# A change to a kernel

A Trainium2 kernel in Tile for eight cores. Each change is traced through the code before it is run; then its result is given, and at the end why.

## The inputs

From the reference program:

~~~python
kernel_name = 'mk_sandwich_d1_jaxref_r4_d56d23'
~~~

The reference program's inputs, by name, type and shape, before any split over the cores:

~~~text
L0_attn_x: bfloat16 [4, 1024, 512]
L0_attn_Wq: bfloat16 [512, 512]
L0_attn_Wk: bfloat16 [512, 128]
L0_attn_Wv: bfloat16 [512, 128]
L0_attn_Wo: bfloat16 [512, 512]
L0_ffn_gate_w: bfloat16 [64, 512]
L0_ffn_gate_up_proj: bfloat16 [64, 512, 384]
L0_ffn_down_proj: bfloat16 [64, 192, 512]
L0_ffn_shared_gate_w: bfloat16 [384, 512]
L0_ffn_shared_up_w: bfloat16 [384, 512]
L0_ffn_shared_down_w: bfloat16 [512, 384]
~~~

## The kernel

This version passes the check below. Parts that the changes do not touch are left out, as marked.

~~~python
import numpy as np
import concourse.bass as bass
import concourse.tile as tile
from concourse import mybir
from concourse.kernels.custom_comms.mesh import tile_mesh_allgather_device, tile_mesh_alltoall_device
G = [list(range(8))]
W8 = ("core_a", "core_b", "hbm")
BF = mybir.dt.bfloat16
F32 = mybir.dt.float32
I32 = mybir.dt.int32
U32 = mybir.dt.uint32
ALU = mybir.AluOpType
ACTF = mybir.ActivationFunctionType
AX = mybir.AxisListType
NB, S, D, E, CAP, I_, SI = 4, 1024, 512, 64, 128, 192, 384
T = NB * S
MAX_SCORE = 60.0
EPS = 1e-5
def input_shard_spec():
    return {
        "L0_attn_x": (None, W8, None),
        "L0_attn_Wq": (None, W8),
        "L0_attn_Wk": (None, W8),
        "L0_attn_Wv": (None, W8),
        "L0_ffn_gate_up_proj": (W8, None, None),
        "L0_ffn_down_proj": (W8, None, None),
    }
def _tables():
    import ml_dtypes
    bf = ml_dtypes.bfloat16
    inv = 1.0 / 10000.0 ** (np.arange(8, dtype=np.float32) / 8)
    fr = np.outer(np.arange(S, dtype=np.float32), inv)
    c, s = np.cos(fr), np.sin(fr)
    rope = np.zeros((128, S), np.float32)
    for h in range(4):
        for d in range(16):
            rope[32 * h + d] = c[:, d // 2]
            rope[32 * h + 16 + d] = (-1.0 if d % 2 == 0 else 1.0) * s[:, d // 2]
    ident = np.eye(128, dtype=np.float32)
    tri = (np.arange(128)[:, None] <= np.arange(128)[None, :]).astype(np.float32)
    rep = np.zeros((128, 128), np.float32)
    for r in range(32):
        for cc in range(128):
            rep[r, cc] = 1.0 if r % 16 == cc % 16 else 0.0
    selb = np.zeros((128, 8, 128), np.float32)
    for e in range(8):
        for a in range(16):
            for b in range(8):
                selb[e * 16 + a, b, 8 * a + b] = 1.0
    diag = np.zeros((128, 8, 8), np.float32)
    for e in range(8):
        diag[e * 16:(e + 1) * 16, e, :] = 1.0
    iota16 = np.tile(np.arange(16, dtype=np.float32)[None], (128, 1))
    hsel = (np.arange(128)[:, None] // 32 == np.arange(4)[None, :]).astype(np.float32)
    lt8 = np.tile((np.arange(8)[None, :] < np.arange(8)[:, None]).astype(np.float32).reshape(1, 64), (128, 1))
    iota1 = np.tile(np.arange(128, dtype=np.float32)[None] + 1, (128, 1))
    big = np.concatenate([ident, tri, rep, hsel, selb.reshape(128, -1), diag.reshape(128, -1), iota16, lt8, iota1],
                         1).astype(bf)
    small = np.zeros((128, 40), np.float32)
    small[:, 0] = np.arange(128)
    small[:, 1] = T + 128 + np.arange(128)
    small[:, 8:40] = (np.arange(32) + 1)[None]
    return rope.astype(bf), big, small
def kernel(tc: tile.TileContext, ins: dict, outs: list) -> None:
    nc = tc.nc
    x, wq, wk, wv = (ins["L0_attn_" + k] for k in ("x", "Wq", "Wk", "Wv"))
    wo = ins["L0_attn_Wo"]
    gw, gup, dwn = ins["L0_ffn_gate_w"], ins["L0_ffn_gate_up_proj"], ins["L0_ffn_down_proj"]
    sg, su, sd = ins["L0_ffn_shared_gate_w"], ins["L0_ffn_shared_up_w"], ins["L0_ffn_shared_down_w"]
    out = outs[0][:, :, :].rearrange("b (r p) d -> b p r d", p=128)
    rope_np, big_np, small_np = _tables()
    rope_d = nc.inline_tensor(rope_np, name="rope_tab")
    big_d = nc.inline_tensor(big_np, name="big_tab")
    small_d = nc.inline_tensor(small_np, name="small_tab")
    with (
        tc.sbuf_pool(name="const", bufs=1) as cp,
        tc.sbuf_pool(name="work", bufs=2) as wp,
        tc.sbuf_pool(name="ptile", bufs=5) as pp,
        tc.psum_pool(name="psS", bufs=2) as psS,
        tc.psum_pool(name="psA", bufs=1) as psA,
        tc.psum_pool(name="psM", bufs=3) as psM,
        tc.tile_pool(name="dram", bufs=1, space=bass.MemoryType.DRAM) as dp,
    ):
        xs = cp.tile([128, NB, D], BF, name="xs")
        xv = x[:, :, :].rearrange("b p d -> p b d")
        nc.sync.dma_start(out=xs[:, 0, :], in_=xv[:, 0, :])
        NCB = big_np.shape[1]
        big = cp.tile([128, NCB], BF, name="big")
        nc.scalar.dma_start(out=big[:, 0:388], in_=big_d[:, 0:388])
        wqs = cp.tile([128, 4, 64], BF, name="wqs")
        nc.scalar.dma_start(out=wqs[:], in_=wq[:, :].rearrange("(k p) c -> p k c", p=128))
        for b in range(1, NB):
            nc.sync.dma_start(out=xs[:, b, :], in_=xv[:, b, :])
        ident, tri, rep = big[:, 0:128], big[:, 128:256], big[0:32, 256:384]
        hsel = big[:, 384:388]
        selb = big[:, 388:388 + 1024].rearrange("p (b s) -> p b s", b=8)
        diag = big[:, 1412:1412 + 64]
        iota16 = big[:, 1476:1492]
        lt8 = big[:, 1492:1556].rearrange("p (e f) -> p e f", e=8)
        iota1 = big[:, 1556:1684]
        wks = cp.tile([128, 4, 16], BF, name="wks")
        nc.scalar.dma_start(out=wks[:], in_=wk[:, :].rearrange("(k p) c -> p k c", p=128))
        wb = cp.tile([128, 4, 48], BF, name="wb")
        nc.scalar.dma_start(out=wb[:, :, 32:48], in_=wv[:, :].rearrange("(k p) c -> p k c", p=128))
        rope = cp.tile([128, S], BF, name="rope")
        nc.scalar.dma_start(out=rope[:], in_=rope_d[:, :])
        ropk = cp.tile([48, S], BF, name="ropk")
        nc.scalar.dma_start(out=ropk[0:32, :], in_=rope_d[0:32, :])
        mhalf = cp.tile([128, 4], F32, name="mhalf")
        nc.gpsimd.memset(mhalf[:], -0.5)
        nc.vector.memset(ropk[32:48, :], 1.0)
        wa = cp.tile([128, 4, 4, 32], BF, name="wa")
        wqv = wqs[:].rearrange("p k (h d) -> p (k h) d", h=4)
        wav = wa[:].rearrange("p k h d -> p (k h) d")
        nc.gpsimd.tensor_copy(wav[:, :, 0:16], wqv)
# ... lines 116 to 120 left out
        xtab = dp.tile([T + 128, D], BF, name="xtab")
        ptab = dp.tile([T + 128, D], BF, name="ptab")
        def misc(shape, dt):
            return psM.tile(shape, dt, name="m", tag="m")
        def rstd(var, n, name):
            r = wp.tile([128, n], F32, name=name)
            ve = wp.tile([128, n], F32, name=name + "e")
            q = wp.tile([128, n], F32, name=name + "q")
            nc.vector.tensor_scalar(ve[:], var, EPS, None, ALU.add)
            nc.vector.tensor_scalar(q[:].bitcast(I32), ve[:].bitcast(I32), 1, None, ALU.arith_shift_right)
            nc.vector.tensor_scalar(r[:].bitcast(I32), q[:].bitcast(I32), -1, 0x5F3759DF, ALU.mult, ALU.add)
            for _ in range(3):
                nc.vector.tensor_tensor(q[:], r[:], r[:], ALU.mult)
                nc.vector.scalar_tensor_tensor(q[:], q[:], -0.5, ve[:], ALU.mult, ALU.mult)
                nc.vector.scalar_tensor_tensor(r[:], q[:], 1.5, r[:], ALU.add, ALU.mult)
            return r
        def lnstats(src, name):
            st = wp.tile([128, 6], F32, name=name + "s")
            nc.vector.bn_stats(st[:], src)
            mv = wp.tile([128, 2], F32, name=name + "mv")
            nc.vector.bn_aggr(mv[:], st[:])
            return mv, rstd(mv[:, 1:2], 1, name + "r")
        def transpose4(src, name, bufs=2):
            ps = misc([128, 4, 128], BF)
            for k in range(4):
                nc.tensor.transpose(ps[:, k, :], src[:, 128 * k:128 * k + 128], ident)
            o = wp.tile([128, 4, 128], BF, name=name, bufs=bufs)
            nc.vector.tensor_copy(o[:], ps[:])
            return o
        state = [dict() for _ in range(NB)]
        mv0 = cp.tile([128, NB, 2], F32, name="mv0")
        r0 = cp.tile([128, NB], F32, name="r0")
        ve0 = cp.tile([128, NB], F32, name="ve0")
        xTs = []
        for grp in ((0,), (1, 2, 3)):
            lo, hi = grp[0], grp[-1] + 1
            for b in grp:
                st6 = wp.tile([128, 6], F32, name="st6")
# ... lines 159 to 162 left out
            for b in grp:
                xn = wp.tile([128, D], BF, name="xn")
                nc.vector.tensor_scalar(xn[:], xs[:, b, :], mv0[:, b, 0:1], r0[:, b:b + 1], ALU.subtract, ALU.mult)
                xTs.append(transpose4(xn, "xT", bufs=4))
        for b in range(NB):
            xall = wp.tile([128, 8, 512], BF, name="xall", tag="b8", bufs=4)
# ... lines 169 to 172 left out
        small = cp.tile([128, 40], F32, name="small")
        wos = cp.tile([128, 4, D], BF, name="wos")
        gws = cp.tile([64, D], BF, name="gws")
        sgs = [pp.tile([128, D], BF, name=f"sg{c}", tag="xg", bufs=10) for c in range(3)]
        sus = [pp.tile([128, D], BF, name=f"su{c}", tag="xg", bufs=10) for c in range(3)]
        sds = [pp.tile([128, SI], BF, name=f"sd{c}", tag="xg", bufs=10) for c in range(4)]
        gus = cp.tile([128, 8, 4, SI], BF, name="gus")
        dns = cp.tile([96, 8, 2, D], BF, name="dns")
        zer = cp.tile([128, 1, D], BF, name="zer")
        ones = cp.tile([128, 128], BF, name="ones")
        nc.gpsimd.memset(ones[:], 1.0)
        nc.gpsimd.memset(zer[:], 0.0)
        vps = []
        for b in range(NB):
            vp = cp.tile([128, 8, 32], BF, name=f"vp{b}")
            nc.vector.memset(vp[:], 0.0)
            nc.vector.memset(vp[:, :, 16:17], 1.0)
            vps.append(vp)
        sentinel = dp.tile([128, 2], BF, name="sentinel")
        hold = nc.sync.dma_start(out=sentinel[:, :], in_=xl[:, 7, 0:2])
        with tc.issue_after(hold.ins):
            nc.sync.dma_start(out=big[:, 388:NCB], in_=big_d[:, 388:NCB])
            nc.sync.dma_start(out=small[:], in_=small_d[:, :])
            nc.sync.dma_start(out=gws[:], in_=gw[:, :])
            for k in range(4):
                nc.sync.dma_start(out=wos[:, k], in_=wo[128 * k:128 * k + 128, :])
            for c in range(3):
                nc.sync.dma_start(out=sgs[c][:], in_=sg[128 * c:128 * c + 128, :])
                nc.sync.dma_start(out=sus[c][:], in_=su[128 * c:128 * c + 128, :])
            for c in range(4):
                nc.sync.dma_start(out=sds[c][:], in_=sd[128 * c:128 * c + 128, :])
            for e in range(8):
                for k in range(4):
                    nc.sync.dma_start(out=gus[:, e, k], in_=gup[e, 128 * k:128 * k + 128, :])
                for k in range(2):
                    nc.sync.dma_start(out=dns[:, e, k], in_=dwn[e, 96 * k:96 * k + 96, :])
            nc.sync.dma_start(out=xtab[T:T + 128, :], in_=zer[:, 0, :])
            for i in range(12):
                nc.sync.dma_start(out=ptab[256 * i:256 * (i + 1), :].rearrange("(k p) d -> p k d", p=128),
                                  in_=zer[:].to_broadcast([128, 2, D]))
            nc.sync.dma_start(out=ptab[T:T + 128, :], in_=zer[:, 0, :])
        sgT = cp.tile([128, 4, SI], BF, name="sgT")
        suT = cp.tile([128, 4, SI], BF, name="suT")
        sdT = cp.tile([128, 3, D], BF, name="sdT")
        gwT = cp.tile([128, 4, E], BF, name="gwT")
        def wT_gate():
            ps = misc([128, 4, 64], BF)
            for k in range(4):
                nc.tensor.transpose(ps[:, k, :], gws[:, 128 * k:128 * k + 128], ident[0:64, 0:64])
            nc.vector.tensor_copy(gwT[:], ps[:])
        def wT_up(src, dst, k):
            ps = misc([128, 3, 128], BF)
            for c in range(3):
                nc.tensor.transpose(ps[:, c, :], src[c][:, 128 * k:128 * k + 128], ident)
            nc.vector.tensor_copy(dst[:, k, :], ps[:].rearrange("p c t -> p (c t)"))
        def wT_down(k):
            ps = misc([128, 4, 128], BF)
            for c in range(4):
                nc.tensor.transpose(ps[:, c, :], sds[c][:, 128 * k:128 * k + 128], ident)
            nc.vector.tensor_copy(sdT[:, k, :], ps[:].rearrange("p c t -> p (c t)"))
        def qkv_units(b):
            st = state[b]
            st["qp"] = wp.tile([128, S], BF, name="qp")
            st["kb"] = wp.tile([48, S], BF, name="kb")
            st["kp"] = wp.tile([128, S], BF, name="kp")
            st["km"] = wp.tile([128, 2], F32, name="km")
            def kv(n):
                xa = st["xall"][:].rearrange("p r (k t) -> p k r t", k=4)
                sl = slice(512 * n, 512 * n + 512)
                pb = misc([48, 512], F32)
                for k in range(4):
                    nc.tensor.matmul(pb[:].rearrange("p (r t) -> p r t", r=4), wb[:, k, :],
                                     xa[:, k, 4 * n:4 * n + 4, :], start=(k == 0), stop=(k == 3))
                nc.vector.tensor_tensor(st["kb"][:, sl], pb[:], ropk[:, sl], ALU.mult)
            def q(n):
                xa = st["xall"][:].rearrange("p r (k t) -> p k r t", k=4)
                sl = slice(512 * n, 512 * n + 512)
                ps = misc([128, 512], F32)
                for k in range(4):
                    nc.tensor.matmul(ps[:].rearrange("p (r t) -> p r t", r=4), wa[:, k].rearrange("p h d -> p (h d)"),
                                     xa[:, k, 4 * n:4 * n + 4, :], start=(k == 0), stop=(k == 3))
                nc.vector.tensor_tensor(st["qp"][:, sl], ps[:], rope[:, sl], ALU.mult)
            def krep(n):
                sl = slice(512 * n, 512 * n + 512)
                pk = misc([128, 512], F32)
                nc.tensor.matmul(pk[:], rep, st["kb"][0:32, sl], start=True, stop=True)
                nc.vector.tensor_scalar(st["kp"][:, sl], pk[:], 1.0, 0.0, ALU.mult, ALU.max,
                                        accum_out=st["km"][:, n:n + 1])
            def vrow(n):
                pv = misc([128, 4, 16], F32)
                for j in range(4):
                    jj = 4 * n + j
                    nc.tensor.matmul(pv[:, j, :], st["kb"][32:48, 128 * jj:128 * jj + 128], ident[32:48, 32:48],
                                     start=True, stop=True)
                nc.vector.tensor_copy(vps[b][:, 4 * n:4 * n + 4, 0:16], pv[:])
            def bound():
                qp, kp, km = st["qp"], st["kp"], st["km"]
                ex = wp.tile([128, 5], F32, name="exb")
                nc.vector.tensor_scalar(qp[:], qp[:], 1.0, 0.0, ALU.mult, ALU.max, accum_out=ex[:, 0:1])
                nc.vector.tensor_scalar(qp[:], qp[:], 1.0, 0.0, ALU.mult, ALU.min, accum_out=ex[:, 1:2])
                nc.vector.tensor_scalar(kp[:], kp[:], 1.0, 0.0, ALU.mult, ALU.min, accum_out=ex[:, 2:3])
                nc.vector.scalar_tensor_tensor(ex[:, 3:4], ex[:, 1:2], -1.0, ex[:, 0:1], ALU.mult, ALU.max)
                nc.vector.tensor_tensor(km[:, 0:1], km[:, 0:1], km[:, 1:2], ALU.max)
                nc.vector.scalar_tensor_tensor(ex[:, 4:5], ex[:, 2:3], -1.0, km[:, 0:1], ALU.mult, ALU.max)
                bd = wp.tile([128, 1], BF, name="bd")
                nc.vector.tensor_tensor(bd[:], ex[:, 3:4], ex[:, 4:5], ALU.mult)
                st["bd"] = bd
            def flag():
                pf = misc([1, 4], F32)
                nc.tensor.matmul(pf[:], st["bd"][:], hsel, start=True, stop=True)
                fx = wp.tile([1, 1], F32, name="fx")
                nc.vector.tensor_reduce(fx[:], pf[:], AX.X, ALU.max)
                fl = wp.tile([1, 1], I32, name="fl")
                nc.vector.tensor_scalar(fl[:], fx[:], 4.0 * MAX_SCORE, None, ALU.is_gt)
                st["fl"] = fl
            return [(0, .85, .6, lambda: kv(0)), (.01, .85, .6, lambda: q(0)), (1, .45, .73, lambda: (krep(0), vrow(0))),
                    (.01, .85, .6, lambda: kv(1)), (.01, .85, .6, lambda: q(1)), (1, .45, .73, lambda: (krep(1), vrow(1))),
                    (.01, 0, .8, bound), (1, .1, .2, flag)]
        steps = []
        for b in range(NB):
            for J in range(2):
                js = [0, 1, 2, 3] if J == 0 else [4, 0, 5, 1, 6, 2, 7, 3]
                for n, j in enumerate(js):
                    steps.append((b, J, j, n == 0, n == len(js) - 1))
        accs = {}
        def s_exp(b, J, j, first, last):
            st = state[b]
            qp, kp = st["qp"], st["kp"]
            qo = 128 * max(0, j - 4 * J)
            pts = []
            for hp in range(2):
                sp = psS.tile([128, 2, 512], F32, name="sp", tag="sp")
                for hh in range(2):
                    h = 2 * hp + hh
                    hs = slice(32 * h, 32 * h + 32)
                    nc.tensor.matmul(sp[:, hh, qo:512], kp[hs, 128 * j:128 * j + 128],
                                     qp[hs, 512 * J + qo:512 * J + 512], start=True, stop=True)
                pt = pp.tile([128, 2, 512], BF, name="pt", bufs=5)
                nc.scalar.activation(pt[:, :, qo:512], sp[:, :, qo:512], ACTF.Exp, scale=0.25)
                pts.append(pt)
            return pts, qo
        def mask_step(b, J, j, first, last, pts, qo):
            if j >= 4 * J:
                for pt in pts:
                    nc.vector.tensor_tensor(pt[:, :, qo:qo + 128], pt[:, :, qo:qo + 128],
                                            tri.unsqueeze(1).to_broadcast([128, 2, 128]), ALU.mult)
        def pv_step(b, J, j, first, last, pts, qo):
            if first:
                accs[(b, J)] = psA.tile([128, 512], F32, name="acc", tag="acc")
            acc = accs[(b, J)]
            for h in range(4):
                nc.tensor.matmul(acc[32 * h:32 * h + 32, qo:512], vps[b][:, j, :], pts[h // 2][:, h % 2, qo:512],
                                 start=first, stop=last, skip_group_check=True)
            if last:
                asb = wp.tile([128, 512], BF, name="asb")
                nc.vector.tensor_copy(asb[:], acc[:])
                state[b]["asb"] = asb
        def exact_attention(b):
            st = state[b]
            qp, kp, on = st["qp"], st["kp"], st["on"]
            fl = nc.values_load(st["fl"][0:1, 0:1], min_val=0, max_val=1)
            with tc.If(fl > 0):
                sc = wp.tile([128, 2, 1024], F32, name="sc", tag="b8", bufs=4)
                pb = wp.tile([128, 4, 1024], BF, name="pb", tag="b8", bufs=4)
                ssb, kcol = sc[:, 0], sc[:, 1]
                prob, pT, bias = pb[:, 0], pb[:, 1].rearrange("p (j q) -> p j q", j=8), pb[:, 2]
                qi = wp.tile([128, 1], F32, name="qi", bufs=1)
                nc.gpsimd.iota(kcol, [[1, 1024]], base=0, channel_multiplier=0, allow_small_or_imprecise_dtypes=True)
                nc.gpsimd.iota(qi[:], [[1, 1]], base=0, channel_multiplier=1, allow_small_or_imprecise_dtypes=True)
                with tc.For_i(0, 8) as i:
                    nc.vector.tensor_scalar(bias, kcol, qi[:], -1.0e30, ALU.is_gt, ALU.mult)
                    for h in range(4):
                        qh = pb[:, 3, 128 * h:128 * h + 128]
                        nc.vector.tensor_scalar(qh, qp[:, bass.ds(i * 128, 128)], hsel[:, h:h + 1], None, ALU.mult)
                        sp = psS.tile([128, 2, 512], F32, name="sx", tag="sp")
                        for n in range(2):
                            nc.tensor.matmul(sp[:, n, :], qh, kp[:, 512 * n:512 * n + 512], start=True, stop=True)
                        nc.vector.tensor_tensor(ssb, sp[:].rearrange("p n c -> p (n c)"), bias, ALU.add)
                        mx = wp.tile([128, 2], F32, name="mx", bufs=1)
                        nc.vector.tensor_reduce(mx[:, 0:1], ssb, AX.X, ALU.max)
                        nc.vector.tensor_scalar(mx[:, 1:2], mx[:, 0:1], -0.25, None, ALU.mult)
                        nc.scalar.activation(prob, ssb, ACTF.Exp, bias=mx[:, 1:2], scale=0.25)
                        tp = psS.tile([128, 8, 128], BF, name="tx", tag="sp")
                        for j in range(8):
                            nc.tensor.transpose(tp[:, j, :], prob[:, 128 * j:128 * j + 128], ident)
                        nc.vector.tensor_copy(pT, tp[:])
                        po = psS.tile([128, 32], F32, name="px", tag="sp")
                        for j in range(8):
                            nc.tensor.matmul(po[:], pT[:, j, :], vps[b][:, j, :], start=(j == 0), stop=(j == 7))
                        rx = wp.tile([128, 1], F32, name="rx", bufs=1)
                        nc.vector.reciprocal(rx[:], po[:, 16:17])
                        nc.vector.tensor_scalar(on[:, bass.ds(i, 1), h, :], po[:, 0:16].unsqueeze(1), rx[:], None, ALU.mult)
                    nc.vector.tensor_scalar(qi[:], qi[:], 128.0, None, ALU.add)
        def norm_out(b, J):
            st = state[b]
            if "on" not in st:
                st["on"] = wp.tile([128, 8, 4, 16], BF, name="on")
            on, asb = st["on"], st["asb"]
            ps = misc([128, 4, 4, 32], F32)
            for i in range(4):
                nc.tensor.matmul(ps[:, i].rearrange("p h d -> p (h d)"), asb[:, 128 * i:128 * i + 128], ident,
                                 start=True, stop=True)
            rc = wp.tile([128, 4, 4, 1], F32, name="rc")
            nc.vector.reciprocal(rc[:], ps[:, :, :, 16:17])
            nc.vector.tensor_tensor(on[:, 4 * J:4 * J + 4], ps[:, :, :, 0:16],
                                    rc[:].to_broadcast([128, 4, 4, 16]), ALU.mult)
            if J == 1:
                exact_attention(b)
                of = wp.tile([128, 8, 64], BF, name="of")
                tile_mesh_alltoall_device(tc, of[:], on[:].rearrange("p i h d -> p i (h d)"), replica_groups=G)
                st["of"] = of
        mws = cp.tile([128, NB, 8, 16], BF, name="mws")
        def post_units(b):
            st = state[b]
            def u1():
                st["oT"] = transpose4(st["of"][:].rearrange("p r f -> p (r f)"), "oT")
            def u2():
                ps = misc([128, 512], F32)
                for k in range(4):
                    nc.tensor.matmul(ps[:], st["oT"][:, k, :], wos[:, k, :], start=(k == 0), stop=(k == 3))
                st["mv"], st["r"] = lnstats(ps[:], "lna")
                st["y"] = ps
            def u3():
                z = cp.tile([128, D], F32, name=f"z{b}")
                nc.vector.scalar_tensor_tensor(z[:], st["y"][:], st["r"][:], xs[:, b, :], ALU.mult, ALU.add)
                st["z"] = z
                st["mv2"], st["r2"] = lnstats(z[:], "lnb")
                mr = cp.tile([128, 1], F32, name=f"mr{b}")
                nc.vector.tensor_tensor(mr[:], st["mv"][:, 0:1], st["r"][:], ALU.mult)
                st["mr"] = mr
            def u4():
                xn2 = wp.tile([128, D], BF, name="xn2")
                nc.vector.tensor_scalar(xn2[:], st["z"][:], st["mv2"][:, 0:1], st["r2"][:], ALU.subtract, ALU.mult)
                st["xn2"] = xn2
                if b == NB - 1:
                    st["xa"] = wp.tile([128, 8, D], BF, name="xa", tag="b8", bufs=4)
                    dst = st["xa"][:]
                else:
                    dst = xtab[S * b:S * b + S, :].rearrange("(r p) f -> p r f", p=128)
                tile_mesh_allgather_device(tc, dst, xn2[:], "R p f -> S p R f", replica_groups=G,
                                           stream="last" if b == NB - 1 else None)
            def u4b():
                st["x2T"] = transpose4(st["xn2"], "xT", bufs=4)
            def u5():
                pg = misc([128, E], F32)
                for k in range(4):
                    nc.tensor.matmul(pg[:], st["x2T"][:, k, :], gwT[:, k, :], start=(k == 0), stop=(k == 3))
                lg = wp.tile([128, E + 2], F32, name="lg")
                nc.vector.memset(lg[:, E:E + 2], -3.0e38)
                nc.vector.tensor_copy(lg[:, 0:E], pg[:])
                m8 = wp.tile([128, 8], F32, name="m8")
                nc.vector.max(m8[:], lg[:, 0:E])
                nm = wp.tile([128, 1], F32, name="nm")
                nc.vector.tensor_scalar(nm[:], m8[:, 0:1], -1.0, None, ALU.mult)
                nc.vector.memset(m8[:, 6:8], -3.0e38)
                lr = wp.tile([128, E + 2], F32, name="lr")
                nc.vector.match_replace(lr[:], m8[:], lg[:], 3.0e38)
                mw = wp.tile([128, 8, 16], BF, name="mw")
                lrv = lr[:, 0:E].rearrange("p (r e) -> p r e", r=8)
                nc.vector.tensor_scalar(mw[:, :, 0:8], lrv, 1.0e38, None, ALU.is_ge)
                ex = wp.tile([128, E], F32, name="ex")
                es = wp.tile([128, 1], F32, name="es")
                nc.scalar.activation(ex[:], lg[:, 0:E], ACTF.Exp, bias=nm[:], accum_out=es[:])
                st["mw"], st["ex"], st["es"] = mw, ex, es
            def u6():
                mw = st["mw"]
                rs = wp.tile([128, 1], F32, name="rs")
                nc.vector.reciprocal(rs[:], st["es"][:])
                nc.vector.scalar_tensor_tensor(mw[:, :, 8:16], st["ex"][:].rearrange("p (r e) -> p r e", r=8), rs[:],
                                               mw[:, :, 0:8], ALU.mult, ALU.mult)
                tile_mesh_alltoall_device(tc, mws[:, b], mw[:], replica_groups=G)
            return [(0, .22, .33, u1), (1.2, .85, .75, u2), (1.5, 0, 1.35, u3), (1.5, 0, .46, u4), (1.2, .22, .33, u4b), (1.2, .15, .75, u5), (1.5, 0, .3, u6)]
        def shared_units(b):
            st = state[b]
            def s1():
                st["pgt"] = misc([128, 3, 128], F32)
                for c in range(3):
                    for k in range(4):
                        nc.tensor.matmul(st["pgt"][:, c, :], sgT[:, k, 128 * c:128 * c + 128], st["x2T"][:, k, :],
                                         start=(k == 0), stop=(k == 3))
                th = wp.tile([128, 3, 128], F32, name="th", bufs=1)
                nc.scalar.activation(th[:], st["pgt"][:], ACTF.Tanh, scale=0.5)
                st["th"] = th
            def s2():
                put = misc([128, 3, 128], F32)
                for c in range(3):
                    for k in range(4):
                        nc.tensor.matmul(put[:, c, :], suT[:, k, 128 * c:128 * c + 128], st["x2T"][:, k, :],
                                         start=(k == 0), stop=(k == 3))
                tg = wp.tile([128, 3, 128], F32, name="tg", bufs=1)
                nc.vector.scalar_tensor_tensor(tg[:], st["th"][:], 1.0, st["pgt"][:], ALU.add, ALU.mult)
                hs = cp.tile([128, 3, 128], BF, name=f"hs{b}")
                nc.vector.scalar_tensor_tensor(hs[:], tg[:], 0.5, put[:], ALU.mult, ALU.mult)
                st["hs"] = hs
            return [(1, .65, 0, s1), (1.2, .65, .94, s2)]
        msum = [None]
        def route_units(b, tail):
            st = state[b]
            M = mws[:, b]
            big_eng = nc.vector if tail else nc.gpsimd
            def r1():
                C = misc([128, 8, 8], F32)
                nc.tensor.matmul(C[:], tri, M[:, :, 0:8], start=True, stop=False, skip_group_check=True)
                if b:
                    nc.tensor.matmul(C[:], ones[:], msum[0][:].unsqueeze(1).to_broadcast([128, 8, 8]),
                                     start=False, stop=False, skip_group_check=True)
                for t in range(7):
                    n = 7 - t
                    nc.tensor.matmul(C[:, t + 1:8, :], ones[:], M[:, t:t + 1, 0:8].to_broadcast([128, n, 8]),
                                     start=False, stop=(t == 6), skip_group_check=True)
                pos = wp.tile([128, 8, 8], I32, name="pos")
                nc.vector.tensor_tensor(pos[:], C[:], M[:, :, 0:8], ALU.mult)
                nc.vector.tensor_scalar(pos[:], pos[:], 1, None, ALU.subtract)
                hl_i = wp.tile([128, 2, 64], I32, name="hli")
                pf = pos[:].rearrange("p t e -> p (t e)")
                nc.vector.tensor_scalar(hl_i[:, 0], pf, 3, None, ALU.arith_shift_right)
                nc.vector.tensor_scalar(hl_i[:, 1], pf, 7, None, ALU.bitwise_and)
                hl = wp.tile([128, 2, 64], BF, name="hl")
                nc.vector.tensor_copy(hl[:], hl_i[:])
                st["hl"] = hl
                if b + 1 < NB:
                    with nc.allow_low_precision("counts up to 32 are exact in bf16"):
                        ms = wp.tile([128, 8], BF, name="ms")
                        nc.vector.tensor_reduce(ms[:], M[:, :, 0:8].rearrange("p t e -> p e t"), AX.X, ALU.add)
                        if b:
                            nc.vector.tensor_tensor(ms[:], ms[:], msum[0][:], ALU.add)
                    msum[0] = ms
            def r2a():
                hl = st["hl"]
                HI = wp.tile([128, 64, 16], BF, name="HI", bufs=3)
                nc.vector.tensor_tensor(HI[:], hl[:, 0].unsqueeze(2).to_broadcast([128, 64, 16]),
                                      iota16.unsqueeze(1).to_broadcast([128, 64, 16]), ALU.is_equal)
                st["HI"] = HI
            def r2():
                HI, hl = st["HI"], st["hl"]
                LO = wp.tile([128, 64, 8], BF, name="LO")
                nc.vector.tensor_tensor(LO[:], hl[:, 1].unsqueeze(2).to_broadcast([128, 64, 8]),
                                      iota16[:, 0:8].unsqueeze(1).to_broadcast([128, 64, 8]), ALU.is_equal)
                LV = wp.tile([128, 8, 3, 8, 8], BF, name="LV", bufs=3)
                LOt = LO[:].rearrange("p (t e) b -> p t (e b)", t=8)
                big_eng.tensor_tensor(LV[:, :, 0].rearrange("p t e b -> p t (e b)"), LOt,
                                      small[:, 8 + 8 * b:16 + 8 * b].unsqueeze(2).to_broadcast([128, 8, 64]), ALU.mult)
                nc.vector.tensor_scalar(LV[:, :, 1].rearrange("p t e b -> p t (e b)"), LOt, small[:, 0:1], None, ALU.mult)
                big_eng.tensor_tensor(LV[:, :, 2], LO[:].rearrange("p (t e) b -> p t e b", t=8),
                                      M[:, :, 8:16].unsqueeze(3).to_broadcast([128, 8, 8, 8]), ALU.mult)
                st["HI"], st["LV"] = HI, LV
            return [(4.5, .3, .8, r1), (1, 0, 1.1, r2a), (.5, 0, .8, r2)]
        def slots(b0, nb):
            Gp = misc([128, 3, 64], F32)
            n = 0
            for b in range(b0, b0 + nb):
                HIt = state[b]["HI"][:].rearrange("p (t e) a -> p t (e a)", t=8)
                LV = state[b]["LV"]
# ... lines 526 to 529 left out
            gm = wp.tile([128, 3, 64], BF, name="gm")
            nc.vector.tensor_tensor(gm[:], Gp[:], diag.unsqueeze(1).to_broadcast([128, 3, 64]), ALU.mult)
            R = misc([128, 3, 8], F32)
# ... lines 533 to 535 left out
            rs = wp.tile([128, 3, 8], F32, name="rsb")
            nc.vector.tensor_copy(rs[:], R[:])
            inv = wp.tile([128, 8], F32, name="inv")
            nc.vector.tensor_scalar(inv[:], rs[:, 0], 0.5, small[:, 1:2], ALU.is_lt, ALU.mult)
            ia = wp.tile([128, 8], F32, name="ia")
            nc.vector.scalar_tensor_tensor(ia[:], rs[:, 0], 128.0, rs[:, 1], ALU.mult, ALU.add)
            idx = wp.tile([128, 8], U32, name="idx")
            nc.vector.scalar_tensor_tensor(idx[:], ia[:], -128.0, inv[:], ALU.add, ALU.add)
            wsl = wp.tile([128, 8], F32, name="wsl")
            nc.vector.tensor_scalar(wsl[:], rs[:, 2], 0.5, None, ALU.mult)
            return idx, wsl, rs
        def gathers(idx):
            xgs = []
            for e in range(8):
                xg = pp.tile([128, D], BF, name="xg", tag="xg", bufs=10)
                nc.gpsimd.indirect_dma_start(xg[:], None, xtab[:, :], bass.IndirectOffsetOnAxis(ap=idx[:, e:e + 1], axis=0))
                xgs.append(xg)
            return xgs
        def expert_pieces(n, trans, xT, wsl, outs, wid):
            gu, hd = {}, {}
            def up(e, half):
                if half == 0:
                    gu[e] = psS.tile([96, 4, 128], F32, name="gu", tag="sp")
                for c in (2 * half, 2 * half + 1):
                    for k in range(4):
                        nc.tensor.matmul(gu[e][:, c, :], gus[:, wid(e), k, 96 * c:96 * c + 96], xT(e, k),
                                         start=(k == 0), stop=(k == 3))
                if half == 0:
                    th = wp.tile([96, 2, 128], F32, name="eth")
                    nc.scalar.activation(th[:], gu[e][:, 0:2, :], ACTF.Tanh, scale=0.5)
                    hd[e] = th
            def hidden(e):
                tg = wp.tile([96, 2, 128], F32, name="etg")
                nc.vector.scalar_tensor_tensor(tg[:], hd[e][:], 1.0, gu[e][:, 0:2, :], ALU.add, ALU.mult)
                h = wp.tile([96, 2, 128], BF, name="ehd")
                nc.vector.tensor_tensor(h[:], tg[:], gu[e][:, 2:4, :], ALU.mult)
                hd[e] = h
            def down(e):
                po = psA.tile([128, 512], F32, name="po", tag="acc")
                for c in range(2):
                    nc.tensor.matmul(po[:], hd[e][:, c, :], dns[:, wid(e), c, :], start=(c == 0), stop=(c == 1))
                if e % 2 == 0:
                    outs.append(pp.tile([128, 2, 512], BF, name="eo", tag="pt", bufs=5))
                nc.scalar.activation(outs[-1][:, e % 2, :], po[:], ACTF.Copy, scale=wsl[:, e:e + 1])
            pieces = [lambda: trans(0)] if trans else []
            for e in range(n):
                if trans and e < n - 1:
                    pieces.append(lambda e=e: trans(e + 1))
                pieces.append(lambda e=e: up(e, 0))
                pieces.append(lambda e=e: up(e, 1))
                if e:
                    pieces.append(lambda e=e: (down(e - 1), hidden(e)))
                else:
                    pieces.append(lambda e=e: hidden(e))
            pieces.append(lambda: down(n - 1))
            return pieces
        ae = {}
        def active_experts():
            ms = msum[0]
            c1 = misc([128, 8], F32)
            nc.tensor.matmul(c1[:], ones[:], ms[:], start=True, stop=True)
            act = wp.tile([128, 8], F32, name="act", bufs=1)
            nc.vector.tensor_scalar(act[:], c1[:], CAP - 0.5, None, ALU.is_lt)
            t64 = wp.tile([128, 8, 8], F32, name="t64", bufs=1)
            nc.vector.tensor_tensor(t64[:], lt8, act[:].unsqueeze(1).to_broadcast([128, 8, 8]), ALU.mult)
            rk = wp.tile([128, 8], F32, name="rk", bufs=1)
            nc.vector.tensor_reduce(rk[:], t64[:], AX.X, ALU.add)
            nc.vector.scalar_tensor_tensor(rk[:], act[:], -100.0, rk[:], ALU.mult, ALU.add)
            ia = wp.tile([128, 8], F32, name="iam", bufs=1)
            nc.vector.tensor_scalar(ia[:], iota16[:, 0:8], 100.0, None, ALU.subtract)
            P = cp.tile([128, 8, 8], BF, name="P")
            nc.vector.tensor_tensor(P[:], rk[:].unsqueeze(1).to_broadcast([128, 8, 8]),
                                    ia[:].unsqueeze(2).to_broadcast([128, 8, 8]), ALU.is_equal)
            ids = cp.tile([128, 9], I32, name="ids")
            with nc.allow_low_precision("one-hot sums of small integers"):
                nc.vector.tensor_tensor(t64[:], P[:], iota16[:, 0:8].unsqueeze(1).to_broadcast([128, 8, 8]), ALU.mult)
                nc.vector.tensor_reduce(ids[:, 0:8], t64[:], AX.X, ALU.add)
                nc.vector.tensor_reduce(ids[:, 8:9], act[:], AX.X, ALU.add)
                nc.vector.tensor_tensor(t64[:], P[:], ms[:].unsqueeze(1).to_broadcast([128, 8, 8]), ALU.mult)
                msr = cp.tile([128, 8], BF, name="msr")
                nc.vector.tensor_reduce(msr[:], t64[:], AX.X, ALU.add)
            ae["P"], ae["ids"], ae["msr"] = P, ids, msr
        def first_slots():
            ae["sl1"] = slots(0, 3)
        def first_gathers():
            ae["xg1"] = gathers(ae["sl1"][0])
        def positions(g):
            M = mws[:, NB - 1]
            gs = slice(4 * g, 4 * g + 4)
            tm = wp.tile([128, 16, 4, 8], BF, name="tm", bufs=1)
            nc.vector.tensor_tensor(tm[:], M.rearrange("p t (v e) -> p (t v) e", v=2).unsqueeze(2).to_broadcast([128, 16, 4, 8]),
                                    ae["P"][:, gs, :].unsqueeze(1).to_broadcast([128, 16, 4, 8]), ALU.mult)
            mr = wp.tile([128, 8, 2, 4], BF, name="mr2", bufs=1)
            with nc.allow_low_precision("one-hot selection is exact"):
                nc.vector.tensor_reduce(mr[:].rearrange("p t v a -> p (t v) a"), tm[:], AX.X, ALU.add)
            C = misc([128, 8, 4], F32)
            nc.tensor.matmul(C[:], ones[:], ae["msr"][:, gs].unsqueeze(1).to_broadcast([128, 8, 4]),
                             start=True, stop=False, skip_group_check=True)
            nc.tensor.matmul(C[:], tri, mr[:, :, 0, :], start=False, stop=False, skip_group_check=True)
            for t in range(7):
                nc.tensor.matmul(C[:, t + 1:8, :], ones[:], mr[:, t:t + 1, 0, :].to_broadcast([128, 7 - t, 4]),
                                 start=False, stop=(t == 6), skip_group_check=True)
            pos = wp.tile([128, 8, 4], F32, name="pos2", bufs=1)
            nc.vector.tensor_tensor(pos[:], C[:], mr[:, :, 0, :], ALU.mult)
            return mr, pos
        def last_round(g, part):
# ... lines 642 to 644 left out
            gp = [psS.tile([128, 2, 512], F32, name="gp", tag="sp") for _ in range(2)]
            oh = []
            for t in range(8):
                if t % 2 == 0:
                    o2 = wp.tile([128, 2, 4, 128], BF, name=f"oh{t}", tag=("qp", "kp")[t // 4])
                o = o2[:, t % 2]
                for a in range(4):
                    nc.vector.tensor_scalar(o[:, a, :], iota1, pos[:, t, a:a + 1], None, ALU.is_equal)
                oh.append(o)
                for k in range(4):
# ... lines 655 to 657 left out
            for k in range(4):
                xt = pp.tile([128, 512], BF, name=f"xk{k}", tag="xg", bufs=10)
                if k % 2:
                    nc.scalar.copy(xt[:], gp[k // 2][:, k % 2, :])
                else:
                    nc.vector.tensor_copy(xt[:], gp[k // 2][:, k % 2, :])
                xk.append(xt)
# ... lines 665 to 668 left out
            wsl = wp.tile([128, 4], F32, name="wsl2", bufs=1)
            nc.vector.tensor_scalar(wsl[:], ws[:], 0.5, None, ALU.mult)
            dt = {}
            def disp(a):
                ps = misc([128, 8, 128], BF)
                for t in range(8):
                    nc.tensor.transpose(ps[:, t, :], oh[t][:, a, :], ident)
                dt[a] = wp.tile([128, 8, 128], BF, name=f"dt{a}", tag=("kb", "LV")[a // 2], bufs=(2, 3)[a // 2])
                nc.vector.tensor_copy(dt[a][:], ps[:])
# ... lines 678 to 683 left out
            for n, pc in enumerate(pieces):
                pc()
                if n % 3 == 0 and len(dt) < 4:
                    disp(len(dt))
            for t2 in range(4):
                sp = psS.tile([128, 2, 512], F32, name="cmb", tag="sp")
                for h in range(2):
                    for a in range(4):
                        nc.tensor.matmul(sp[:, h, :], dt[a][:, 2 * t2 + h, :], eo[a // 2][:, a % 2, :],
                                         start=(a == 0), stop=(a == 3))
                if g == 0:
                    nc.vector.tensor_copy(part[:, 2 * t2, :], sp[:, 0, :])
                    nc.scalar.copy(part[:, 2 * t2 + 1, :], sp[:, 1, :])
                else:
                    nc.vector.tensor_tensor(part[:, 2 * t2:2 * t2 + 2, :], part[:, 2 * t2:2 * t2 + 2, :], sp[:], ALU.add)
        def scatter(idx, outs, e):
            nc.gpsimd.indirect_dma_start(ptab[:, :], bass.IndirectOffsetOnAxis(ap=idx[:, e:e + 1], axis=0),
                                         outs[e // 2][:, e % 2, :], None, compute_op=ALU.add)
        def collect(b, src):
            pr = wp.tile([128, 8, D], BF, name="pr", tag="b8", bufs=4)
            tile_mesh_alltoall_device(tc, pr[:], src, replica_groups=G, stream=(None, "f1", "f2", "last")[b])
            state[b]["pr"] = pr
        def final(b):
# ... lines 707 to 709 left out
            for k in range(3):
                nc.tensor.matmul(ps[:], st["hs"][:, k, :], sdT[:, k, :], start=(k == 0), stop=False)
            for q in range(8):
                nc.tensor.matmul(ps[:], ident, pr[:, q, :], start=False, stop=(q == 7))
            mv, rr = lnstats(ps[:], "lnf")
            y = wp.tile([128, D], F32, name="y")
            nc.vector.scalar_tensor_tensor(y[:], ps[:], rr[:], st["z"][:], ALU.mult, ALU.add)
            cc = wp.tile([128, 1], F32, name="cc")
            nc.vector.scalar_tensor_tensor(cc[:], mv[:, 0:1], rr[:], st["mr"][:], ALU.mult, ALU.add)
            yo = wp.tile([128, D], BF, name="yo")
            nc.vector.tensor_scalar(yo[:], y[:], cc[:], None, ALU.subtract)
            ya = wp.tile([128, 8, D], BF, name="ya", tag="b8", bufs=4)
            tile_mesh_allgather_device(tc, ya[:], yo[:], "R p f -> S p R f", replica_groups=G,
                                       stream=(None, "f1", "f2", "last")[b])
            nc.sync.dma_start(out=out[b], in_=ya[:])
        class Chain:
            def __init__(self, units, start=0.0):
                self.u, self.ready = list(units), start + units[0][0]
        def run_chains(chains, now, pe, dve, force=()):
            for ch in list(chains):
                while ch.u and (ch in force or (ch.ready <= now and pe > 0 and dve > 0)):
                    _, p, d, fn = ch.u.pop(0)
                    fn()
                    pe -= p
                    dve -= d
                    if ch.u:
                        ch.ready = now + ch.u[0][0]
                        if ch.u[0][0] > 0 and ch not in force:
                            break
            return pe, dve
        wunits = [(0, .15, .3, wT_gate)]
        wunits += [(0, .2, .3, lambda s_=s_, d_=d_, k=k: wT_up(s_, d_, k)) for s_, d_ in ((sgs, sgT), (sus, suT)) for k in range(4)]
        wunits += [(0, .22, .35, lambda k=k: wT_down(k)) for k in range(3)]
        dur = [1.8, 1.4, .95, .55, 1.8, 1.8, 1.4, 1.8, .95, 1.8, .55, 1.8]
        eng = {mybir.EngineType.PE, mybir.EngineType.Activation, mybir.EngineType.DVE, mybir.EngineType.Pool}
        with tc.manual_schedule(engines=eng):
            u0 = qkv_units(0)
            for u in u0[:6]:
                u[3]()
            now, pe, dve = 0.0, 0.0, 0.0
            u1q = qkv_units(1)
            qch = Chain(u0[6:] + [(2, *u1q[0][1:])] + u1q[1:], 2.0)
            wch = Chain(wunits, 18.0)
            low = [wch]
            prev = None
            for i, stp in enumerate(steps):
                b, J, j, first, last = stp
                k = i % 12
                if k == 0 and b:
                    run_chains([qch], now, 0, 0, force=[qch])
                    if b + 1 < NB:
                        qch = Chain(qkv_units(b + 1), now)
                    pch = post_units(b - 1) + route_units(b - 1, False)
                    if b == 3:
                        pch += [(.01, .02, 1.5, active_experts), (.01, .8, 1.2, first_slots), (.01, 0, 0, first_gathers)]
                    low = low[:-1] + [Chain(pch, now + 4.0)] + low[-1:]
                cur = (stp, s_exp(*stp))
                norm = None
                if prev is not None:
                    pv_step(*prev[0], *prev[1])
                    if prev[0][4]:
                        norm = prev[0][:2]
                pe = min(pe, .3) + max(0, 1.3 * dur[k] - .95)
                dve = min(dve, .5) + 1.2 * dur[k] - (.4 if j >= 4 * J else 0)
                pe, dve = run_chains([qch] + low, now, pe, dve)
                low = [c for c in low if c.u]
                mask_step(*stp, *cur[1])
                if norm:
                    norm_out(*norm)
                    pe, dve = pe - .25, dve - 1.0
                now += 1.5 * dur[k]
                prev = cur
            pv_step(*prev[0], *prev[1])
            norm_out(3, 1)
            for c in low:
                run_chains([c], now, 0, 0, force=[c])
            sl1, xg1 = ae["sl1"], ae["xg1"]
            eo1, xT1 = [], {}
            def trans1(e):
                xT1[e] = transpose4(xg1[e], "xgT")
            bg = expert_pieces(8, trans1, lambda e, k: xT1[e][:, k, :], sl1[1], eo1, lambda e: e)
            def halves(b):
                s1, s2 = (u[3] for u in shared_units(b))
                return [s1, s2]
            for b in range(3):
                bg += halves(b)
            def fillbg(n):
                for _ in range(n):
                    if bg:
                        bg.pop(0)()
# ... lines 800 to 822 left out
            part = wp.tile([128, 8, D], BF, name="part", tag="b8", bufs=4)
# ... lines 824 to 835 left out
~~~

## The check

Each version is built for the chip and then run in the instruction-level simulator with its race detector on. The run must end, and the outputs must be finite and agree with the reference within bounds. A version can fail by a data race, a semaphore race, a deadlock, NaN or inf, wrong values, a read of memory that it has not written, or a refusal by the build. The simulator fills memory that was never written with NaN and refuses most reads of bytes that still belong to an earlier tile. Tile gives a tile its slot at its first write; tiles of one tag take their slots in the order in which the code first writes them, while other ready work may be reordered; a deadlock over slots is found when the kernel is built.

## Change 1, to the kernel above

~~~diff
--- before.py
+++ after.py
@@ -54,7 +54,8 @@
     hsel = (np.arange(128)[:, None] // 32 == np.arange(4)[None, :]).astype(np.float32)
     lt8 = np.tile((np.arange(8)[None, :] < np.arange(8)[:, None]).astype(np.float32).reshape(1, 64), (128, 1))
     iota1 = np.tile(np.arange(128, dtype=np.float32)[None] + 1, (128, 1))
-    big = np.concatenate([ident, tri, rep, hsel, selb.reshape(128, -1), diag.reshape(128, -1), iota16, lt8, iota1],
+    neg = (tri - 1.0) * 65536.0
+    big = np.concatenate([ident, tri, rep, hsel, neg, selb.reshape(128, -1), diag.reshape(128, -1), iota16, lt8, iota1],
                          1).astype(bf)
     small = np.zeros((128, 40), np.float32)
     small[:, 0] = np.arange(128)
@@ -86,18 +87,19 @@
         nc.sync.dma_start(out=xs[:, 0, :], in_=xv[:, 0, :])
         NCB = big_np.shape[1]
         big = cp.tile([128, NCB], BF, name="big")
-        nc.scalar.dma_start(out=big[:, 0:388], in_=big_d[:, 0:388])
+        nc.scalar.dma_start(out=big[:, 0:516], in_=big_d[:, 0:516])
         wqs = cp.tile([128, 4, 64], BF, name="wqs")
         nc.scalar.dma_start(out=wqs[:], in_=wq[:, :].rearrange("(k p) c -> p k c", p=128))
         for b in range(1, NB):
             nc.sync.dma_start(out=xs[:, b, :], in_=xv[:, b, :])
         ident, tri, rep = big[:, 0:128], big[:, 128:256], big[0:32, 256:384]
         hsel = big[:, 384:388]
-        selb = big[:, 388:388 + 1024].rearrange("p (b s) -> p b s", b=8)
-        diag = big[:, 1412:1412 + 64]
-        iota16 = big[:, 1476:1492]
-        lt8 = big[:, 1492:1556].rearrange("p (e f) -> p e f", e=8)
-        iota1 = big[:, 1556:1684]
+        neg = big[:, 388:516]
+        selb = big[:, 516:516 + 1024].rearrange("p (b s) -> p b s", b=8)
+        diag = big[:, 1540:1540 + 64]
+        iota16 = big[:, 1604:1620]
+        lt8 = big[:, 1620:1684].rearrange("p (e f) -> p e f", e=8)
+        iota1 = big[:, 1684:1812]
         wks = cp.tile([128, 4, 16], BF, name="wks")
         nc.scalar.dma_start(out=wks[:], in_=wk[:, :].rearrange("(k p) c -> p k c", p=128))
         wb = cp.tile([128, 4, 48], BF, name="wb")
@@ -191,7 +193,7 @@
         sentinel = dp.tile([128, 2], BF, name="sentinel")
         hold = nc.sync.dma_start(out=sentinel[:, :], in_=xl[:, 7, 0:2])
         with tc.issue_after(hold.ins):
-            nc.sync.dma_start(out=big[:, 388:NCB], in_=big_d[:, 388:NCB])
+            nc.sync.dma_start(out=big[:, 516:NCB], in_=big_d[:, 516:NCB])
             nc.sync.dma_start(out=small[:], in_=small_d[:, :])
             nc.sync.dma_start(out=gws[:], in_=gw[:, :])
             for k in range(4):
@@ -306,16 +308,16 @@
                     h = 2 * hp + hh
                     hs = slice(32 * h, 32 * h + 32)
                     nc.tensor.matmul(sp[:, hh, qo:512], kp[hs, 128 * j:128 * j + 128],
-                                     qp[hs, 512 * J + qo:512 * J + 512], start=True, stop=True)
+                                     qp[hs, 512 * J + qo:512 * J + 512], start=True, stop=(j < 4 * J),
+                                     skip_group_check=True)
+                if j >= 4 * J:
+                    for hh in range(2):
+                        nc.tensor.matmul(sp[:, hh, qo:qo + 128], ident, neg, start=False, stop=True,
+                                         skip_group_check=True)
                 pt = pp.tile([128, 2, 512], BF, name="pt", bufs=5)
                 nc.scalar.activation(pt[:, :, qo:512], sp[:, :, qo:512], ACTF.Exp, scale=0.25)
                 pts.append(pt)
             return pts, qo
-        def mask_step(b, J, j, first, last, pts, qo):
-            if j >= 4 * J:
-                for pt in pts:
-                    nc.vector.tensor_tensor(pt[:, :, qo:qo + 128], pt[:, :, qo:qo + 128],
-                                            tri.unsqueeze(1).to_broadcast([128, 2, 128]), ALU.mult)
         def pv_step(b, J, j, first, last, pts, qo):
             if first:
                 accs[(b, J)] = psA.tile([128, 512], F32, name="acc", tag="acc")
@@ -751,33 +753,30 @@
             qch = Chain(u0[6:] + [(2, *u1q[0][1:])] + u1q[1:], 2.0)
             wch = Chain(wunits, 18.0)
             low = [wch]
-            prev = None
+            prev = norm = None
             for i, stp in enumerate(steps):
                 b, J, j, first, last = stp
                 k = i % 12
                 if k == 0 and b:
                     run_chains([qch], now, 0, 0, force=[qch])
                     if b + 1 < NB:
-                        qch = Chain(qkv_units(b + 1), now)
+                        qch = Chain(qkv_units(b + 1), now + 4.0)
                     pch = post_units(b - 1) + route_units(b - 1, False)
                     if b == 3:
                         pch += [(.01, .02, 1.5, active_experts), (.01, .8, 1.2, first_slots), (.01, 0, 0, first_gathers)]
                     low = low[:-1] + [Chain(pch, now + 4.0)] + low[-1:]
                 cur = (stp, s_exp(*stp))
-                norm = None
                 if prev is not None:
                     pv_step(*prev[0], *prev[1])
-                    if prev[0][4]:
-                        norm = prev[0][:2]
-                pe = min(pe, .3) + max(0, 1.3 * dur[k] - .95)
-                dve = min(dve, .5) + 1.2 * dur[k] - (.4 if j >= 4 * J else 0)
+                pe = min(pe, .3) + max(0, 1.1 * dur[k] - .75)
+                dve = min(dve, .5) + 1.1 * dur[k]
                 pe, dve = run_chains([qch] + low, now, pe, dve)
                 low = [c for c in low if c.u]
-                mask_step(*stp, *cur[1])
                 if norm:
                     norm_out(*norm)
                     pe, dve = pe - .25, dve - 1.0
-                now += 1.5 * dur[k]
+                norm = prev[0][:2] if prev is not None and prev[0][4] else None
+                now += 1.3 * dur[k]
                 prev = cur
             pv_step(*prev[0], *prev[1])
             norm_out(3, 1)
~~~

### Trace

1. Hunks in order.
 - `_tables`: adds `neg = (tri - 1.0) * 65536.0` after `hsel` in `big`.
 - Column slices: first DMA becomes 0:516; `neg` is 388:516; `selb`, `diag`, `iota16`, `lt8`, `iota1` move by 128.
 - Late DMA on sync starts at 516.
 - `s_exp`: score matmuls get `stop=(j < 4 * J)` and `skip_group_check`; on diagonal steps two matmuls `ident, neg` add into `sp[:, hh, qo:qo + 128]` (tag `sp`). `mask_step` is removed.
 - Loop: `norm` is carried one more iteration, the q chain starts at `now + 4.0`, budgets and the clock change, and the mask call goes.

2. Columns. ident 128, tri 256, rep 384, hsel 388, neg 516, selb 1540, diag 1604, iota16 1620, lt8 1684, iota1 1812. Every new slice agrees, and the concatenation order is the same. `neg` is written by `big[:, 0:516]` on the scalar queue, whose writes Tile tracks before the first PE read. The late DMA covers 516:1812, so no column is missed. Growth is 256 bytes per partition, which is small.

3. Mask sense. `sp` has keys on partitions and queries on the free axis, since `kp` is stationary. `tri[k, q]` is 1 for k <= q, so `neg` is 0 there and -65536 for k > q. A matmul computes lhsT.T @ rhs, and `ident.T @ neg` is `neg`. Both operands are bf16 in SBUF, 128 by 128, and -65536 is a power of two. After `scale=0.25` the argument is near -16384 and Exp gives 0, as the old multiplication by `tri` did. Rounding a masked score at that magnitude does not matter. For J=0, j=2: qo=256, columns 256:384 get the mask, which is the diagonal block. For J=1, j=4: qo=0, queries 512:640 against keys 512:640. For j=0, J=1 no mask is due and `stop` is True. All agree with `mask_step`.

4. Accumulation bits. `sp` is [128, 2, 512] F32, so each hh is one 2 KiB bank. Could the second head's `start=True` clear the first head's bits before the mask adds? It targets the other bank, and the Trainium skill's PSUM page says a first_mm clears only the bank that holds its output. The score matmul writes all 128 partitions and columns qo:512, setting those bits; the mask lies within qo:qo+128 and adds. The ACT read covers qo:512, all written, and Tile makes it wait for the last PE write to the bank. The stop flag over part of the columns has no hardware effect, and the group check is skipped on both matmuls. Sound.

5. Row tiles. The score matmul has K=32 at rows 32h; the mask has K=128 over all rows. Do two TensorE writes to one bank collide? The PSUM page gives the collision for different row tiles of one tiling mode, which can run at once. The mask occupies every row group, including the one the score matmul is in, so it is no disjoint row tile beside it, and the TensorE page says matmuls start and complete in program order. The bank's score matmul is also separated from its mask by another. The skill does not state the mixed-mode case outright, so some doubt stays.

6. Removed mask. `pt` is now written by ACT only and read by `pv_step`; no explicit waits went with the block. Both use qo:512. Four `pt` tiles are live out of 5 slots. `tri` still serves `r1`.

7. Delayed `norm_out`. Step k=3 (last of J=0) has its `pv_step` at k=4, `norm` is set at the end of k=4, and `norm_out` comes at k=5. Step k=11 has its `pv_step` at k=0 of the next batch and `norm_out` at k=1. `asb` sits in `state[b]` and is next replaced well after that. At i=47 `prev` is step 46, not last, so `norm` ends as None and the trailing `norm_out(3, 1)` is the only one for that block. None is lost or doubled.

8. Does `u1` run before `st["of"]` exists? The post chain is ready at n0+4.0, n0 being the clock at k=0. At k=1 the clock is n0+1.3*1.8 = n0+2.34, not ready. At k=2 it is n0+2.34+1.82 = n0+4.16, so `u1` may run there, after `norm_out(b-1, 1)` at the end of k=1. Closed.

9. Slots of `qp` and `kp` (2 each). `exact_attention(b-1)` reads them at k=1 of batch b. Is `q(0)` of batch b+1, which takes the same slot, ordered earlier? With `now + 4.0`, `kv(0)` comes at k=2 at the earliest and `q(0)` later, because run_chains breaks on the 0.01 delay. So the reader is ordered first and no slot cycle forms. `fl(b-1)` is written before: for batch 0 `flag` is forced at i=12, and `norm_out(0, 1)` is at i=13. Tag `b8`: the `sc`/`pb` of batch 0 come after `xall(0)` and `xall(1)` are fully read, the latter through the same force at i=12.

10. Do the new budgets let `u5` run before `wT_gate` writes `gwT`? Batch 0 clocks: k1 2.34, k2 4.16, k3 5.395, k4 6.11, k5 8.45, k6 10.79, k7 12.61, k8 14.95, k9 16.185, k10 18.525, k11 19.24. The chain runs bound k1, flag k2, kv0 k5 (ready 6.16), q0 k6, krep k7, kv1 k8 (pe -0.255), q1 k9 (pe 0.125), krep k10 (pe -0.325). At k10 the `wch` chain is ready but pe is negative. At k11 pe = -0.325+1.23 = 0.905 and dve = 0.375+1.98 = 2.355; bound leaves dve 1.555, then `wT_gate` and four `wT_up` run. At k12 six more units run, leaving one `wT_down`, which k13 can take (pe -0.055+0.79). `u5` of batch 0 cannot come before k=2 of batch 1 plus four more units. So `gwT` is written first, and the `sgs`/`sus`/`sds` slots are read long before `first_gathers`.

11. Chain order. Once `wch` is gone, `low[:-1] + [new] + low[-1:]` places a new chain before a leftover one. The delays of post plus route sum to 14.1 after the start at +4, in a batch of 21.58, so at most the last units slip. The new chain cannot start before +4.0, and its `r1` needs eight units first, so `msum` from the older route is set by then. `active_experts` is partly left out, but its place after route(2) is unchanged in the chain. Collectives shift identically on all cores.

12. Weighing. The columns, bits, slots and carried `norm` close. The riskiest new access is the K=128 `ident, neg` matmul accumulating into a bank just written with K=32; it closes by `start=False` over columns set by `start=True` in that same bank, and by matmul program order. The tightest ordering, `of` before `u1`, closes by `Chain(pch, now + 4.0)` against 2.34 at k=1. A pass is forecast.

Verdict before the run: it passes the check (chance of passing: 84 in 100).

### Result

The version passed the check.

## Why change 1 passed

A near version deadlocked:

~~~text
concourse.bass_interp.DeadlockException: Deadlock detected!
Tile qp_703 (needed by I-767, InstTensorTensor from kernel.py::256) is waiting for a slot of tag 'qp' (without tag= or offset=, a tile's tag is its name) of pool 'work' (bufs=2); all of that tag's slots are held by qp_346, qp_392.
If the tiles on a line above must be live at the same time, raise bufs= for their tag or give some of them another tag.
Core 0, ins I-774, InstReciprocal from kernel.py::378 deadlocked waiting for instruction I-767, InstTensorTensor from kernel.py::256 to start in instruction I-774
[cut]
~~~

From that version to this one:

~~~diff
--- before.py
+++ after.py
@@ -761,5 +761,5 @@
                     run_chains([qch], now, 0, 0, force=[qch])
                     if b + 1 < NB:
-                        qch = Chain(qkv_units(b + 1), now)
+                        qch = Chain(qkv_units(b + 1), now + 4.0)
                     pch = post_units(b - 1) + route_units(b - 1, False)
                     if b == 3:
~~~

It could most easily have broken at the two `qp` slots. The change carries `norm` one iteration on, so `norm_out(b - 1, 1)`, whose `exact_attention` reads the older `qp`, now comes after `run_chains` at k=1, not at k=0. A query chain started at `now` would write `kv(0)` at k=0 and `q(0)` at k=1, ahead of that reader, and `q(0)` first-writes a third `qp`.

The near version, with `Chain(qkv_units(b + 1), now)`, shows it: `qp_703` waits while `qp_346` and `qp_392` hold both slots. The `InstReciprocal` I-774 waits for I-767 to start. Counted from the hunk headers of the diff, line 256 is the rope product in `q` (I-767) and line 378 the `rc` reciprocal of `norm_out` (I-774). With the Vector order fixed by `tc.manual_schedule`, the release lies behind the instruction that waits for it.

`now + 4.0` prevents that. The clock is n0+2.34 at k=1 and n0+4.16 at k=2, so `kv(0)` comes at k=2 at the earliest and `q(0)` at k=3, after the reader. The old kernel was protected because `norm_out` ran at k=0.

The rule that a tile takes its slot at first write comes from the check; the two waits come from the message. That the older `qp` is released only behind I-774, which closes the cycle, is read from the code.

The trace in hindsight. The forecast was right. Step 9 decided it: it put `q(0)` after the `exact_attention` that reads the older `qp`, through `now + 4.0`. Steps 9 and 11 hold false claims. Step 9 says that for batch 0 `flag` is forced at i=12, and that `xall(1)` is fully read through the same force. By step 10's own clocks batch 0's `flag` runs at k2 and the last read of `xall(1)`, `q1`, at k9; the force at i=12 takes batch 1's `flag`. The order that step 9 needs still holds. Step 11 says "its `r1` needs eight units first"; `post_units` returns seven (`u1`, `u2`, `u3`, `u4`, `u4b`, `u5`, `u6`), so seven precede `r1`. The same step's "at most the last units slip" is a guess, since it sums delays and not the budgets. It is also false there that `active_experts` is partly left out: the function is printed whole, and its place after route(2) in the chain can be read. The pass settles the slot order and the mask's values in the simulator. It does not settle step 5's doubt for the chip: a K=128 matmul after K=32 ones in one bank is not run there.

To carry over. When a change delays the last reader of a rotating tile under `tc.manual_schedule`, recount at which iteration the first write of that tag comes that needs this tile's slot (here, with two slots, that of the third `qp`), and see that it still follows the reader.
